# A change to a kernel

A Trainium2 kernel in raw Bass. Each change is traced through the code before it is run; then its result is given, and at the end why.

## The inputs

The reference program's inputs, by name, type and shape:

~~~text
x: float32 [4, 512, 512]
ctx_2048: float32 [4, 1024, 512]
mask_BxS2_bf1: bool [4, 1024]
L0_attn_wq_comp: float32 [512, 128]
L0_attn_wq_up: float32 [128, 2048]
L0_attn_wk: float32 [512, 128]
L0_attn_wv: float32 [512, 128]
L0_attn_q_norm_w: float32 [128]
L0_attn_k_norm_w: float32 [128]
L0_attn_sink_logit: float32 [16]
L0_attn_out_w1: float32 [4, 512, 512]
L0_attn_out_w2: float32 [2048, 512]
L0_xattn_Wq: float32 [512, 512]
L0_xattn_Wk: float32 [512, 128]
L0_xattn_Wv: float32 [512, 128]
L0_xattn_Wo: float32 [512, 512]
L0_ffn_w_gate: float32 [2048, 512]
L0_ffn_w_up: float32 [2048, 512]
L0_ffn_w_down: float32 [512, 2048]
~~~

## The kernel

This version passes the check below. Parts that the changes do not touch are left out, as marked.

~~~python
import concourse.bass as bass
from concourse import mybir
from contextlib import ExitStack
F32 = mybir.dt.float32
F32R = mybir.dt.float32r
BF16 = mybir.dt.bfloat16
U8 = mybir.dt.uint8
U32 = mybir.dt.uint32
ALU = mybir.AluOpType
ACT = mybir.ActivationFunctionType
AXX = mybir.AxisListType.X
P = 128
B, T, D = 4, 512, 512
DC = D // P
TILES = B * T // P
# ... lines 16 to 19 left out
STEPS = TILES * GROUPS
# ... lines 21 to 25 left out
F = 2048
FFN_CHUNKS = 24
MAGIC = 1.5 * 2.0 ** 23
# ... lines 29 to 37 left out
class CrossFetch:
    def __init__(self, nc, stack, shared, ctx_t, wq, wk, wv):
        def sem(name):
            return stack.enter_context(nc.semaphore("x_" + name))
# ... lines 42 to 61 left out
def decoder_layer(nc, ins, out):
# ... lines 63 to 66 left out
    with ExitStack() as stack:
        shared = stack.enter_context(nc.sbuf_tensor("shared", [P, 9216], F32))
        ident = stack.enter_context(nc.sbuf_tensor("ident", [P, P], F32))
        ident_bf = stack.enter_context(nc.sbuf_tensor("ident_bf", [P, P], BF16))
# ... lines 71 to 80 left out
        phase_self_attention(nc, ins["x"].rearrange("b t d -> (b t) d"), x1, ins["L0_attn_wq_comp"], ins["L0_attn_wq_up"],
                             ins["L0_attn_wk"], ins["L0_attn_wv"], ins["L0_attn_q_norm_w"], ins["L0_attn_k_norm_w"],
                             ins["L0_attn_sink_logit"], ins["L0_attn_out_w1"], ins["L0_attn_out_w2"],
                             ins["c_rope"], ins["c_window"], ins["c_ident"], shared, w_mean, ident, ident_bf, rows, x1_stored,
# ... lines 85 to 88 left out
        phase_feed_forward(nc, x2, out.rearrange("b t d -> (b t) d"), ins["c_had"], shared, ident, ident_bf, x2_stored, w_mean,
                           ffn_quant, ffn_in, ffn_x, ffn_x_in, hq_first, first_max)
def phase_self_attention(nc, x_rows, x1_rows, wq_comp, wq_up, wk, wv, q_norm_w, k_norm_w, sink,
                         w1t, w2, c_rope, c_window, c_ident, shared, w_mean, ident, ident_bf, rows, x1_stored, ffn_w, ffn_quant, ffn_total, fetch):
    with ExitStack() as stack:
        def sb(name, shape, dt=F32):
            return stack.enter_context(nc.sbuf_tensor("a_" + name, shape, dt))
        def ps(name, shape=(P, 512)):
            return stack.enter_context(nc.psum_tensor("a_" + name, list(shape), F32))
        sems = []
        def sem(name):
            sems.append(stack.enter_context(nc.semaphore("a_" + name)))
            return sems[-1]
# ... lines 102 to 218 left out
        def tile_of(c, ahead):
            return (c + ahead) // 4 if (c + ahead) % 4 == 0 and 0 <= (c + ahead) // 4 < TILES else None
# ... lines 221 to 244 left out
        def _(sp):
# ... lines 246 to 291 left out
            for c in range(STEPS + 4):
# ... lines 293 to 307 left out
                if c == 57:
                    sp.wait_ge(qckT_made, TILES)
                    fetch.late(sp, x1_rows)
                if c % 4 == 3 and 0 <= (c - 7) // 4 < TILES:
# ... lines 312 to 314 left out
                    if t + XR1 < TILES:
                        load_x(t + XR1)
        @block.scalar
        def _(act):
# ... lines 319 to 328 left out
            act.activation(ident_bf[:, :], ident[:, :], ACT.Copy).then_inc(round_ready, 1)
# ... lines 330 to 333 left out
            for c in CS:
# ... lines 335 to 367 left out
                if 0 <= c - 24 < FFN_CHUNKS:
# ... lines 369 to 371 left out
                    act.activation(f_raw[:, k % 2, :], f_raw[:, k % 2, :], ACT.Copy, scale=f_scale[:, k // 8:k // 8 + 1], bias=MAGIC)\
# ... lines 373 to 412 left out
        def _(dve):
            dve.memset(half_neg[:, :], -0.5).then_inc(const_ready, 1)
            dve.memset(f_clip[:, :], MAGIC + 1.0).then_inc(const_ready, 1)
            dve.wait_ge(const_in, 96)
            dve.tensor_tensor(out=qk_w[:, :], in0=norm_w[:, 0, :], in1=norm_w[:, 1, :], op=ALU.mult).then_inc(const_ready, 1)
            dve.tensor_scalar(neg_sinks[:, :], sinks[:, :], -1.0, None, ALU.mult).then_inc(const_ready, 1)
            dve.wait_ge(const_ready, 4)
            def split_part(m):
                dve.wait_ge(part_hi_ready, m + 1)
                dve.tensor_tensor(out=parts[m][2], in0=raw_part(m), in1=parts[m][1].bitcast(F32), op=ALU.subtract)\
                    .then_inc(part_lo_ready, 1)
            for c in CS:
                t = tile_of(c, 9)
                if t is not None:
# ... lines 427 to 431 left out
                    dve.tensor_scalar(ln_var[:, :], mv[:, 1:2], EPS_LN, None, ALU.add).then_inc(var_ready, 1)
                t = tile_of(c, 8)
                if t is not None:
                    dve.wait_ge(rstd_ready, t + 1)
                    dve.tensor_scalar(ln_bias[:, :], mv[:, 0:1], ln_rstd[:, :], -1.0, ALU.mult, ALU.mult).then_inc(bias_ready, 1)
                for m in {-7: (0, 1, 2), -4: (3, 4), -3: (5, 6)}.get(c, ()):
                    split_part(m)
                if 0 <= c - 25 < FFN_CHUNKS:
                    k = c - 25
                    dve.wait_ge(f_clip_ready, k + 1)
                    dve.tensor_scalar(f_quant[:, k % 4, :], f_quant[:, k % 4, :], 2.0, 1.0, ALU.min, ALU.subtract).then_inc(f_quant_ready, 1)
                t = tile_of(c, 6)
                if t is not None:
                    dve.wait_ge(hT_hi_ready, t + 1)
                    dve.tensor_tensor(out=hT_lo[:, :, :], in0=ps_front[:, :].rearrange("p (a b) -> p a b", a=DC),
                                      in1=hT_hi[:, :, :].bitcast(F32), op=ALU.subtract).then_inc(hT_lo_ready, 1)
                t = tile_of(c, 5)
                if t is not None:
                    dve.wait_ge(k_ss_ready, t + 1)
                    dve.tensor_scalar(k_ss[:, 1:2], k_ss[:, 0:1], 1.0 / P, EPS_RMS, ALU.mult, ALU.add).then_inc(k_eps_ready, 1)
                t = tile_of(c, 3)
                if t is not None:
                    dve.wait_ge(qckT_hi_ready, 2 * t + 2)
                    dve.tensor_tensor(out=qcT_lo[:, t % 2, :], in0=ps_front[:, 0:P], in1=qcT_hi[:, t % 2, :].bitcast(F32),
                                      op=ALU.subtract).then_inc(qckT_lo_ready, 1)
                    cols = slice(t % TPB * P, t % TPB * P + P)
                    dve.tensor_tensor(out=kT_lo[:, cols], in0=ps_front[:, P:2 * P], in1=kT_hi[:, cols].bitcast(F32),
                                      op=ALU.subtract).then_inc(qckT_lo_ready, 1)
                if c % 4 == 3 and 0 <= (c - 7) // 4 < TILES:
# ... lines 461 to 464 left out
                    dve.tensor_tensor(out=x1[:, t % 2, :], in0=ps_out[:, :], in1=xt[:, t % XR1, :], op=ALU.add).then_inc(x1_ready, 1)
                for m in merged_heads(c):
                    dve.wait_ge(w12_hi_ready, m + 1)
                    dve.tensor_tensor(out=w12_lo[:, m, :], in0=merge_bank(m), in1=w12_hi[:, m, :].bitcast(F32), op=ALU.subtract)\
                        .then_inc(w12_lo_ready, 1)
                if 0 <= c < STEPS:
# ... lines 471 to 478 left out
                    for j in range(G1):
                        dve.tensor_scalar(neg_max[:, c % 2, j:j + 1], s_max[:, c % 2, j:j + 1], neg_r[:, c % 4, j:j + 1],
                                          neg_sinks[:, G1 * g + j:G1 * g + j + 1], ALU.mult, ALU.min).then_inc(neg_max_ready, 1)
                if 0 <= c - 2 < STEPS:
                    k = c - 2
                    dve.wait_ge(aT_hi_ready, k + 1)
                    dve.tensor_tensor(out=aT_lo[:, k % 2, :], in0=ps_a[:, :], in1=aT_hi[:, k % 2, :].bitcast(F32), op=ALU.subtract)\
                        .then_inc(aT_lo_ready, 1)
                if 0 <= c + 1 < STEPS:
                    k = c + 1
                    dve.wait_ge(q_r_ready, k + 1)
                    dve.tensor_scalar(neg_r[:, k % 4, :], q_r[:, k % 4, :], -1.0, None, ALU.mult).then_inc(neg_r_ready, 1)
                    dve.wait_ge(qT_hi_ready, k + 1)
                    dve.tensor_tensor(out=qT_lo[:, k % 2], in0=ps_qT[:, :].rearrange("p (a b) -> p a b", a=G1),
                                      in1=qT_hi[:, k % 2].bitcast(F32), op=ALU.subtract).then_inc(qT_lo_ready, 1)
                if 0 <= c - 1 < STEPS:
# ... lines 495 to 498 left out
                    dve.tensor_tensor(out=pT_own[:, :].rearrange("p (a b) -> p a b", a=G1), in0=ps_pT[:, :].rearrange("p (a b) -> p a b", a=G1),
                                      in1=own_part, op=ALU.mult).then_inc(pT_own_ready, 1)
                    if len(blocks(k // 4)) == 2:
                        dve.tensor_tensor(out=pT_prev[:, :].rearrange("p (a b) -> p a b", a=G1), in0=ps_pT[:, :].rearrange("p (a b) -> p a b", a=G1),
                                          in1=prev_part, op=ALU.mult).then_inc(pT_prev_ready, 1)
                if 0 <= c + 2 < STEPS:
                    k = c + 2
                    dve.wait_ge(q_sq_ready, k + 1)
                    dve.tensor_reduce(out=q_ss[:, k % 2, :], in_=q_sq[:, :, :], axis=AXX, op=ALU.add).then_inc(q_ss_ready, 1)
                    dve.wait_ge(q_ss_ready, k + 1)
                    dve.tensor_scalar(q_ss[:, k % 2, :], q_ss[:, k % 2, :], P * EPS_RMS, None, ALU.add).then_inc(q_eps_ready, 1)
                    if 0 <= c < FFN_CHUNKS:
                        dve.wait_ge(f_abs_in[c % 4], 16 * (c // 4 + 1))
                        dve.tensor_reduce(out=f_part[:, c:c + 1], in_=f_abs[:, c % 4, :], axis=AXX, op=ALU.add,
                                          apply_absolute_value=True).then_inc(f_part_ready, 1)
                    if c in (8, 16, 24):
                        m = c // 8 - 1
                        dve.wait_ge(f_part_ready, 8 * m + 8)
                        dve.tensor_reduce(out=f_sum[:, m:m + 1], in_=f_part[:, 8 * m:8 * m + 8], axis=AXX, op=ALU.add).then_inc(f_sum_ready, 1)
                    if c in (14, 22, 30):
                        m = c // 8 - 1
                        dve.wait_ge(f_all_in, 16 * (m + 1))
                        dve.tensor_reduce(out=f_total[:, m:m + 1], in_=f_all[:, m, :], axis=AXX, op=ALU.add).then_inc(f_total_ready, 1)
                        dve.wait_ge(f_total_ready, m + 1)
                        dve.tensor_scalar(w_mean[:, m:m + 1], f_total[:, m:m + 1], 1.0 / (D * F), EPS_Q, ALU.mult, ALU.max)\
# ... lines 524 to 530 left out
        def _(pool):
            pool.wait_ge(const_ready, 4)
            pool.wait_ge(const_in, 96)
            def rotate(x, tmp, n4, heads, mul_ready, count, rope_ready):
# ... lines 535 to 537 left out
                pool.tensor_tensor(out=tmp[:, :, 0, :], in0=x[:, :, 0:ROT], in1=cos, op=ALU.mult).then_inc(mul_ready, 1)
                pool.tensor_tensor(out=tmp[:, :, 1, 0:32], in0=x[:, :, 32:64], in1=nsin, op=ALU.mult).then_inc(mul_ready, 1)
                pool.tensor_tensor(out=tmp[:, :, 1, 32:64], in0=x[:, :, 0:32], in1=psin, op=ALU.mult).then_inc(mul_ready, 1)
                pool.wait_ge(mul_ready, count)
                pool.tensor_tensor(out=x[:, :, 0:ROT], in0=tmp[:, :, 0, :], in1=tmp[:, :, 1, :], op=ALU.add).then_inc(rope_ready, 1)
            for c in CS:
# ... lines 544 to 547 left out
                if 0 <= c + 2 < STEPS:
# ... lines 549 to 552 left out
                    pool.tensor_tensor(out=q_sq[:, :, :], in0=q[:, k % 2], in1=q[:, k % 2], op=ALU.mult).then_inc(q_sq_ready, 1)
# ... lines 554 to 556 left out
                if t is not None:
# ... lines 558 to 562 left out
                    pool.tensor_tensor(out=qck[:, P:], in0=qck[:, P:], in1=qk_w[:, :], op=ALU.mult).then_inc(k_w_ready, 1)
                if 0 <= c < STEPS:
                    g = c % 4
                    pool.wait_ge(neg_max_ready, 4 * c + 4)
                    pool.tensor_tensor(out=sink_arg[:, c % 2, :], in0=neg_max[:, c % 2, :], in1=sinks[:, G1 * g:G1 * g + G1],
                                       op=ALU.add).then_inc(sink_arg_ready, 1)
                    pool.wait_ge(sink_exp_ready, c + 1)
                    pool.wait_ge(exp_ready, 4 * c + 4)
                    pool.tensor_tensor(out=den[:, c % 2, :], in0=row_sum[:, c % 2, :], in1=sink_exp[:, c % 2, :], op=ALU.add)\
                        .then_inc(den_ready, 1)
                    pool.wait_ge(inv_ready, c + 1)
                    pool.tensor_tensor(out=p[:, c % 2, :, :], in0=p[:, c % 2, :, :],
                                       in1=inv_den[:, c % 2, :].unsqueeze(2).to_broadcast([P, G1, P]), op=ALU.mult).then_inc(p_ready, 1)
# ... lines 576 to 730 left out
def phase_cross_attention(nc, x1_rows, x2_rows, ctx_t, mask, wo, c_slopes, c_slope_cols, c_key_rows, c_max_rows, shared, ident, rows, x1_stored,
                          x2_stored, fetch, ffn_quant, ffn_in, ffn_x, ffn_x_in, hq_first, first_max):
    with ExitStack() as stack:
        def sb(name, shape, dt=F32):
            return stack.enter_context(nc.sbuf_tensor("x_" + name, shape, dt))
        def ps(name, shape):
            return stack.enter_context(nc.psum_tensor("x_" + name, list(shape), F32))
        sems = []
        def sem(name):
            sems.append(stack.enter_context(nc.semaphore("x_" + name)))
            return sems[-1]
# ... lines 742 to 830 left out
        def jobs_until(name, part, batch):
            return finished.index((name, part, batch)) + 1
# ... lines 833 to 845 left out
        def _(sp):
# ... lines 847 to 895 left out
            for j in range(2):
                sp.wait_ge(x1_stored[j], 16 * (TILES // 2))
# ... lines 898 to 958 left out
        def _(act):
# ... lines 960 to 975 left out
            def evacuate(name, i, b):
# ... lines 977 to 982 left out
                if name == "Q":
                    if b and i == 0:
                        act.wait_ge(q_spread[3], queries_spread(3, b - 1))
                    elif b or i == 3:
# ... lines 987 to 1005 left out
            for i in range(TPB):
                act.wait_ge(first_norm_made, i + 1)
                bank = (ps_a[:, 0, :], ps_a[:, 1, :], ps_o[0][:, :], ps_o[1][:, :])[i]
                act.activation(hT[:, :, i * P:(i + 1) * P], bank.rearrange("p (c n) -> p c n", c=DC), ACT.Copy)\
# ... lines 1010 to 1023 left out
            for c, r in UNITS:
# ... lines 1025 to 1057 left out
                if (c, r) == (HEADS, 0):
                    act.wait_ge(first_max_ready, 3)
                    act.activation(first_row, first_row, ACT.Copy, scale=first_max[:, 2:3], bias=MAGIC).then_inc(first_round_ready, 1)
# ... lines 1061 to 1063 left out
                if work:
# ... lines 1065 to 1067 left out
                    elif r < 2:
# ... lines 1069 to 1071 left out
        def _(dve):
            dve.memset(half_neg[:, :], -0.5).then_inc(half_ready, 1)
            dve.memset(eps[:, :], EPS_LN).then_inc(half_ready, 1)
            dve.memset(clip_bias[:, :], MAGIC + QB - 1.0).then_inc(half_ready, 1)
# ... lines 1076 to 1081 left out
            def biases(b):
                dve.wait_ge(rstd_ready, b + 1)
                for i in range(TPB):
                    dve.tensor_scalar(ln_bias[:, i:i + 1], mv[:, i, 0:1], ln_rstd[:, i:i + 1], -1.0, ALU.mult, ALU.mult)\
                        .then_inc(bias_ready, 1)
            def first_mask_to_row():
                dve.wait_ge(mask_in, 16)
                for j in range(2):
                    dve.tensor_scalar(mask_row[32 * j:32 * j + 1, :], mask_u8[32 * j:32 * j + 1, j * 512:(j + 1) * 512],
                                       MASKED, MASKED, ALU.mult, ALU.subtract).then_inc(mask_ready, 1)
# ... lines 1092 to 1094 left out
            def evacuate(name, i, b):
                done = jobs_until(name, i, b)
                dve.wait_ge(job_made, done)
                if name == "K":
                    dve.wait_ge(job_hi_ready, highs_until[(name, i, b)])
                    cols = slice(i * 512, (i + 1) * 512)
                    dve.tensor_tensor(out=k_lo[:, cols], in0=ps_j[:, :], in1=k_hi[:, cols].bitcast(F32), op=ALU.subtract)\
                        .then_inc(job_read, 1)
                if name == "Q":
                    dve.wait_ge(job_hi_ready, highs_until[(name, i, b)])
                    dve.scalar_tensor_tensor(out=q_lo[:, :], in0=ps_j[:, :], scalar=QSCALE, in1=q_hi[:, :].bitcast(F32),
                                             op0=ALU.mult, op1=ALU.subtract).then_inc(job_read, 1)
                if name == "V":
                    dve.wait_ge(job_hi_ready, highs_until[(name, i, b)])
                    at = V[:, b % 2, 4 * i:4 * i + 4, :, :]
                    dve.tensor_tensor(out=at[:, :, :, DH:2 * DH],
                                      in0=ps_j[:, :].rearrange("p (t g d) -> p t g d", g=GX, d=DH),
                                      in1=at[:, :, :, 0:DH].bitcast(F32), op=ALU.subtract).then_inc(job_read, 1)
                if name == "out":
                    residual(ps_j, TPB * b + i)
            def residual(bank, k):
                dve.wait_ge(res_in[k % 3], 16 * (k // 3 + 1))
                dve.tensor_tensor(out=x1t[:, k % 3, :], in0=bank[:, :], in1=x1t[:, k % 3, :], op=ALU.add).then_inc(job_read, 1)
            def last_residual(bank, i):
# ... lines 1119 to 1123 left out
                dve.tensor_tensor(out=last_rows(i), in0=bank, in1=last_rows(i), op=ALU.add).then_inc(job_read, 1)
# ... lines 1125 to 1135 left out
            def numerator(k):
                j, G = k % HPG, k // HPG
                dve.wait_ge(o_copied, k + 1)
                dve.tensor_tensor(out=num[j * DH:(j + 1) * DH, G % 2, :], in0=ps_o[k % 2][0:DH, :], in1=pv_lo, op=ALU.add)\
                    .then_inc(num_ready, 1)
            def inverse(G, k):
                if k == 0:
                    dve.wait_ge(den_copied, HPG * (G + 1))
                part = den[:, G % 2, k * P:(k + 1) * P]
                dve.reciprocal(part, part).then_inc(inv_ready, 1)
# ... lines 1146 to 1150 left out
            def first_k(i):
# ... lines 1152 to 1154 left out
                dve.tensor_tensor(out=k_lo[:, cols], in0=ps_b[:, i, :], in1=k_hi[:, cols].bitcast(F32), op=ALU.subtract)\
# ... lines 1156 to 1169 left out
            def first_q_lo(i):
                hi, lo = q_stage(i, 0)
                dve.wait_ge(first_q_hi_ready, i + 1)
                dve.scalar_tensor_tensor(out=lo, in0=(ps_j[:, :], ps_x[:, :])[i], scalar=QSCALE, in1=hi.bitcast(F32),
                                         op0=ALU.mult, op1=ALU.subtract).then_inc(first_q_ready, 1)
            dve.wait_ge(first_q_made, 1)
            for j in range(2):
                dve.wait_ge(first_heads_hi_ready, j + 1)
                dve.scalar_tensor_tensor(out=Q[2 * DH:3 * DH, j, :], in0=ps_j[j * DH:(j + 1) * DH, :], scalar=QSCALE,
                                         in1=Q[0:DH, j, :].bitcast(F32), op0=ALU.mult, op1=ALU.subtract).then_inc(first_heads_lo_ready, 1)
            first_q_lo(0)
            for c, r in UNITS:
# ... lines 1182 to 1198 left out
                if r == 2 and 0 <= c + 1 < HEADS:
                    dve.wait_ge(max_made, c + 2)
                    dve.tensor_tensor(out=Q[ROWS:ROWS + 7, (c + 1) % HX, :].rearrange("a (j n) -> a j n", j=TPB),
                                      in0=ps_x[0:7, 0:P].unsqueeze(1).to_broadcast([7, TPB, P]),
                                      in1=max_places.rearrange("a (j n) -> a j n", j=TPB), op=ALU.mult).then_inc(max_row_ready, 1)
# ... lines 1204 to 1209 left out
                if c == HEADS - 1 and r >= 2:
# ... lines 1211 to 1213 left out
                    dve.tensor_tensor(out=p_lo[:, v % 3, blocks], in0=p[:, v % 3, blocks], in1=p_hi[:, r, blocks].bitcast(F32), op=ALU.subtract)\
# ... lines 1215 to 1222 left out
                if (c, r) == (HEADS - 2, 0):
                    dve.wait_ge(first_rstd_ready, 1)
                    dve.tensor_scalar(ln_bias[:, 0:1], mv[:, 0, 0:1], ln_rstd[:, 0:1], -1.0, ALU.mult, ALU.mult).then_inc(first_bias_ready, 1)
                if (c, r) == (HEADS - 1, 2):
# ... lines 1227 to 1230 left out
                    dve.tensor_scalar(first_max[:, 1:2], first_max[:, 0:1], EPS_Q, 1.0 / QB, ALU.max, ALU.mult).then_inc(first_max_ready, 1)
# ... lines 1232 to 1249 left out
        def _(pool):
            def deviations(b):
                pool.wait_ge(mv_ready, TPB * (b + 1))
                pool.tensor_tensor(out=ln_var[:, :], in0=mv[:, :, 1], in1=eps[:, :], op=ALU.add).then_inc(var_ready, 1)
                pool.wait_ge(var_ready, b + 1)
                pool.tensor_tensor(out=ln_rstd[:, :], in0=ln_var[:, :], in1=half_neg[:, :], op=ALU.pow).then_inc(rstd_ready, 1)
            def normalise(G):
# ... lines 1257 to 1260 left out
                pool.tensor_tensor(out=aT[:, G % (GX + 1), :], in0=num[:, G % 2, :], in1=den[:, G % 2, :], op=ALU.mult).then_inc(aT_ready, 1)
# ... lines 1262 to 1271 left out
            for c, r in UNITS:
                v, b, hh = 4 * c + r, c // HX, c % HX
                if 0 <= c < HEADS and v != 4 * HEADS - 2:
# ... lines 1275 to 1280 left out
                    pool.tensor_tensor(out=p_lo[:, v % 3, blocks], in0=p[:, v % 3, blocks], in1=p_hi[:, r, blocks].bitcast(F32), op=ALU.subtract)\
# ... lines 1282 to 1286 left out
                if (c, r) == (HEADS - 3, 1):
                    pool.wait_ge(first_mv_ready, 1)
                    pool.tensor_tensor(out=ln_var[:, 0:1], in0=mv[:, 0, 1:2], in1=eps[:, 0:1], op=ALU.add).then_inc(first_var_ready, 1)
# ... lines 1290 to 1293 left out
            G = HEADS // HPG - 1
            pool.wait_ge(num_ready, HEADS)
            pool.wait_ge(job_made, jobs_until("out", 3, (G - GX - 1) // GX))
            for k in range(TPB):
                cols = slice(k * P, (k + 1) * P)
                pool.wait_ge(inv_ready, 4 * G + k + 1)
                pool.tensor_tensor(out=aT[:, G % (GX + 1), cols], in0=num[:, G % 2, cols], in1=den[:, G % 2, cols], op=ALU.mult).then_inc(aT_ready, 1)
        @block.tensor
        def _(pe):
# ... lines 1303 to 1328 left out
            for i in range(TPB):
                bank = (ps_a[:, 0, :], ps_a[:, 1, :], ps_o[0][:, :], ps_o[1][:, :])[i]
                pe.wait_ge(h_ready, i + 1)
                for a in range(DC):
                    last = pe.transpose(bank[:, a * P:(a + 1) * P], xt[:, i, a * P:(a + 1) * P], ident[:, :])
# ... lines 1334 to 1345 left out
            for c, r in UNITS:
# ... lines 1347 to 1395 left out
                if 0 <= w < 4 * HEADS:
# ... lines 1397 to 1406 left out
                    bank = ps_o[kw % 2]
                    if w < 4 * HEADS - 2:
                        pe.wait_ge(lo_ready, w + 1)
                    elif w == 4 * HEADS - 2:
# ... lines 1411 to 1414 left out
                    for j in range(2):
                        vs = V[:, bw % 2, 2 * rw + j, gw, :]
                        pe.matmul(bank[0:ROWS, :], vs, p_hi[:, rw, j], start=(rw == 0 and j == 0), stop=False)
                        last = pe.matmul(bank[0:ROWS, :], vs, p_lo[:, w % 3, j], start=False, stop=(rw == 3 and j == 1))
# ... lines 1419 to 1430 left out
                for k, i in last_out.get((c, r), ()):
                    G = GX * (B - 1) + k
# ... lines 1433 to 1451 left out
            G = HEADS // HPG - 1
# ... lines 1453 to 1456 left out
QB = 128.0
HB = 256
XR = 8
NQ = TILES * 4
def phase_feed_forward(nc, x2_rows, out_rows, c_had, shared, ident, ident_bf, x2_stored, w_mean, ffn_quant, ffn_in, ffn_x, ffn_x_in, hq_first, first_max):
    with ExitStack() as stack:
        def sb(name, shape, dt=F32):
            return stack.enter_context(nc.sbuf_tensor("f_" + name, shape, dt))
        def ps(name, shape, dt=F32):
            return stack.enter_context(nc.psum_tensor("f_" + name, list(shape), dt))
        sems = []
        def sem(name):
            sems.append(stack.enter_context(nc.semaphore("f_" + name)))
            return sems[-1]
# ... lines 1471 to 1473 left out
        wg = shared[:, 0:4096].bitcast(BF16).rearrange("p (c n) -> p c n", c=DC)
        wu = shared[:, 4096:8192].bitcast(BF16).rearrange("p (c n) -> p c n", c=DC)
        wd = sb("wd", [P, FC, D], BF16)
        warm = sb("warm", [P, 1])
        x_rest = sb("x_rest", [P, XR - 2, D])
        xt = ffn_x + [x_rest[:, j, :] for j in range(XR - 2)]
        y_out = sb("y_out", [P, 2, D])
        stats = sb("stats", [P, 6])
        mv = sb("mv", [P, 2])
        ln_var = sb("ln_var", [P, 1])
        ln_rstd = sb("ln_rstd", [P, 1])
        ln_bias = sb("ln_bias", [P, 1])
        h = sb("h", [P, D])
        h_max = sb("h_max", [P, 3])
        hr = sb("hr", [P, D])
        clip_bias = sb("clip_bias", [P, 1])
        hq = sb("hq", [P, D], BF16)
        gate_scale = sb("gate_scale", [P, 2])
        up_scale = sb("up_scale", [P, 4, 2])
        hqT = sb("hqT", [P, 2, DC, P], BF16)
        gate = sb("gate", [P, 2, 512])
        f = sb("f", [P, 2, F])
        fC = sb("fC", [P, 1024])
        fB = sb("fB", [P, 3, F])
        zr = sb("zr", [P, 2, F])
        fA = sb("fA", [P, F])
        fT_hi = sb("fT_hi", [P, 2, 4, P], F32R)
        fT_lo = sb("fT_lo", [P, 2, 4, P], F32R)
        z_half = sb("z_half", [P, 2])
        z_max = sb("z_max", [P, 4])
        z_deq = sb("z_deq", [P, 4])
        zq = sb("zq", [P, F], BF16)
        zqT = sb("zqT", [P, 2, 8, P], BF16)
        ps_g = ps("ps_g", (P, 512))
        ps_u = ps("ps_u", (P, 512))
        ps_t = [ps(f"ps_t{k}", (P, 512)) for k in range(2)]
# ... lines 1510 to 1515 stand in the diff
        const_ready, had_ready = sem("const_ready"), sem("had_ready")
        stats_ready, mv_ready, var_ready, rstd_ready, ln_bias_ready, h_ready, h_max_ready = (
            sem(n) for n in ("stats_ready", "mv_ready", "var_ready", "rstd_ready", "ln_bias_ready", "h_ready",
                             "h_max_ready"))
        hr_ready, hq_ready, hqT_made, hqT_ready, scale_ready = (
            sem(n) for n in ("hr_ready", "hq_ready", "hqT_made", "hqT_ready", "scale_ready"))
        gate_ready, up_ready, silu_ready, f_ready, fC_ready, fA_ready, fB_ready = (
            sem(n) for n in ("gate_ready", "up_ready", "silu_ready", "f_ready", "fC_ready", "fA_ready", "fB_ready"))
# ... lines 1524 to 1535 stand in the diff
                eng.wait_ge(fA_ready, 4 * n + q)
            a = f[:, n % 2, q * 512:(q + 2) * 512].rearrange("p (u s n) -> p u s n", u=2, s=2)
            o = fC[:, :].rearrange("p (u s n) -> p u s n", u=2, s=2)
            eng.tensor_tensor(out=o[:, :, 0, :], in0=a[:, :, 0, :], in1=a[:, :, 1, :], op=ALU.add).then_inc(fC_ready, 1)
            eng.tensor_tensor(out=o[:, :, 1, :], in0=a[:, :, 0, :], in1=a[:, :, 1, :], op=ALU.subtract).then_inc(fC_ready, 1)
            eng.wait_ge(fC_ready, 4 * n + q + 2)
            if n >= 1:
                eng.wait_ge(fB_ready, 2 * n)
            eng.tensor_tensor(out=fA[:, q * 512:(q + 1) * 512], in0=fC[:, 0:512], in1=fC[:, 512:], op=ALU.add).then_inc(fA_ready, 1)
            eng.tensor_tensor(out=fA[:, (q + 1) * 512:(q + 2) * 512], in0=fC[:, 0:512], in1=fC[:, 512:], op=ALU.subtract)\
                .then_inc(fA_ready, 1)
        def between_halves(eng, n, half):
            eng.wait_ge(fA_ready, 4 * (n + 1))
            if n >= 3:
                eng.wait_ge(fT_made, 4 * (n - 2))
            eng.tensor_tensor(out=fB[:, n % 3, half * 1024:(half + 1) * 1024], in0=fA[:, 0:1024], in1=fA[:, 1024:],
                               op=ALU.subtract if half else ALU.add).then_inc(fB_ready, 1)
        stack.callback(clear_semaphores, nc, sems + ffn_in + ffn_x_in + x2_stored)
        block = stack.enter_context(nc.Block())
        @block.sync
        def _(sp):
            for n in range(2, XR):
                sp.dma_start(xt[n], x2_rows[n * P:(n + 1) * P, :]).then_inc(x_in[n], 16)
            sp.dma_start(wd[:, :, :], ffn_quant[2].rearrange("p (c n) -> p c n", c=FC)).then_inc(ffn_in[2], 16)
            for n in range(TILES):
                sp.wait_ge(out_ready, n + 1)
                sp.dma_start(out_rows[n * P:(n + 1) * P, :], y_out[:, n % 2, :]).then_inc(stored[n % 2], 16)
                if n + XR < TILES:
                    if n + XR > TPB * (B - 1):
                        sp.wait_ge(x2_stored[(n + XR) % 3], 16 * 5)
                    sp.dma_start(xt[n % XR], x2_rows[(n + XR) * P:(n + XR + 1) * P, :]).then_inc(x_in[n % XR], 16)
            for j in range(2):
                sp.wait_ge(stored[j], 16 * (TILES // 2))
        @block.scalar
        def _(act):
            act.dma_start(had_raw[:, :, :], c_had.rearrange("p (a n) -> p a n", a=2)).then_inc(had_in, 16)
            act.wait_ge(const_ready, 2)
            act.activation(warm[:, :], half_neg[:, :], ACT.Silu)
# ... lines 1574 to 1580 stand in the diff
                    .then_inc(zq_ready, 1)
            for c in steps:
                i, n = c % 4, c // 4
                if c == 5:
                    act.wait_ge(had_in, 16)
                    act.activation(had[:, :, :], had_raw[:, :, :], ACT.Copy).then_inc(had_ready, 1)
                if quarter(c, 10):
                    act.wait_ge(fT_made, c - 9)
                    if quarter(c, 12):
# ... lines 1590 to 1596 stand in the diff
                        act.wait_ge(down_ready, 4 * (m - 1) + 2)
                    act.activation(zqT[:, 0], ps_q[:, :, :], ACT.Copy, bias=1.0 - QB).then_inc(zqT_ready, 1)
                if quarter(c, 0):
                    act.wait_ge(gate_ready, c + 1)
                    act.wait_ge(scale_ready, 3 * (n + 1))
                    if c >= 2:
                        act.wait_ge(f_ready, c - 1)
                    act.activation(gate[:, c % 2, :], ps_g[:, :], ACT.Silu, scale=gate_scale[:, n % 2:n % 2 + 1])\
                        .then_inc(silu_ready, 1)
                if i == 1 and 1 <= n + 1 < TILES:
                    m = n + 1
                    act.wait_ge(ln_bias_ready, m)
                    if m >= 2:
                        act.wait_ge(h_max_ready, 3 * (m - 1))
                    act.activation(h[:, :], xt[m % XR], ACT.Identity, scale=ln_rstd[:, :], bias=ln_bias[:, :])\
                        .then_inc(h_ready, 1)
                if i == 2 and 1 <= n + 1 < TILES:
                    m = n + 1
                    act.wait_ge(h_max_ready, 3 * m)
                    act.wait_ge(h_ready, m)
                    act.activation(hr[:, :], h[:, :], ACT.Copy, scale=h_max[:, 2:3], bias=MAGIC).then_inc(hr_ready, 1)
                    act.wait_ge(hr_ready, m)
# ... lines 1619 to 1631 stand in the diff
                    act.wait_ge(zr_ready, 4 * (m + 1))
                    act.wait_ge(z_max_ready, 4 * (m + 1))
                    quantise(m, 0)
        @block.vector
# ... lines 1636 to 1643 stand in the diff
                    if m >= 2:
                        dve.wait_ge(stored[m % 2], 16 * (m // 2))
                    dve.scalar_tensor_tensor(out=y_out[:, m % 2, :], in0=ps_d[:, :], scalar=z_deq[:, m % 4:m % 4 + 1],
                                             in1=xt[m % XR], op0=ALU.mult, op1=ALU.add).then_inc(out_ready, 1)
                if i == 0 and n in range(TILES):
                    if n >= 2:
                        dve.wait_ge(silu_ready, 4 * (n - 1))
                    row_max = h_max[:, 1:2] if n else first_max[:, 1:2]
                    dve.tensor_scalar(gate_scale[:, n % 2:n % 2 + 1], row_max, w_mean[:, 0:1], None, ALU.mult)\
                        .then_inc(scale_ready, 1)
                    dve.tensor_scalar(up_scale[:, n % 4, 0:1], row_max, w_mean[:, 1:2], F ** -0.5, ALU.mult, ALU.mult)\
                        .then_inc(scale_ready, 1)
                    dve.wait_ge(scale_ready, 3 * n + 2)
                    dve.tensor_scalar(up_scale[:, n % 4, 1:2], up_scale[:, n % 4, 0:1], QB, None, ALU.mult)\
                        .then_inc(scale_ready, 1)
                if i == 1 and quarter(c, 13) or i == 3 and quarter(c, 15):
                    m, half = (c - 13) // 4, i // 2
                    dve.wait_ge(zr_ready, 4 * m + 2 * half + 2)
                    dve.tensor_reduce(out=z_half[:, half:half + 1], in_=zr[:, m % 2, half * 1024:(half + 1) * 1024], axis=AXX,
                                      op=ALU.max, apply_absolute_value=True).then_inc(z_half_ready, 1)
                    if half:
                        dve.wait_ge(z_half_ready, 2 * m + 2)
                        dve.tensor_scalar(z_max[:, 0:1], z_half[:, 0:1], z_half[:, 1:2], up_scale[:, m % 4, 0:1], ALU.max, ALU.mult)\
                            .then_inc(z_max_ready, 1)
                        dve.wait_ge(z_max_ready, 4 * m + 1)
                        dve.tensor_scalar(z_max[:, 1:2], z_max[:, 0:1], EPS_Q, None, ALU.max).then_inc(z_max_ready, 1)
                        dve.wait_ge(z_max_ready, 4 * m + 2)
# ... lines 1671 to 1680 stand in the diff
                    between_halves(dve, n - 1, 0)
                    between_halves(dve, n - 1, 1)
                if i == 2 and quarter(c, 18):
                    m = (c - 18) // 4
# ... lines 1685 to 1691 stand in the diff
                        dve.wait_ge(z_made, c - 11)
                    dve.tensor_tensor(out=fT_lo[:, c % 2], in0=ps_t[c % 2][:, :].rearrange("p (a n) -> p a n", a=4),
                                      in1=fT_hi[:, c % 2].bitcast(F32), op=ALU.subtract).then_inc(fT_lo_ready, 1)
                if i == 1 and 1 <= n + 1 < TILES:
                    m = n + 1
                    dve.wait_ge(rstd_ready, m)
                    dve.tensor_scalar(ln_bias[:, :], mv[:, 0:1], ln_rstd[:, :], -1.0, ALU.mult, ALU.mult).then_inc(ln_bias_ready, 1)
                if i == 2 and 1 <= n + 1 < TILES:
                    m = n + 1
                    dve.wait_ge(h_ready, m)
                    dve.tensor_reduce(out=h_max[:, 0:1], in_=h[:, :], axis=AXX, op=ALU.max, apply_absolute_value=True)\
                        .then_inc(h_max_ready, 1)
                    dve.wait_ge(h_max_ready, 3 * m - 2)
                    dve.tensor_scalar(h_max[:, 1:2], h_max[:, 0:1], EPS_Q, 1.0 / QB, ALU.max, ALU.mult).then_inc(h_max_ready, 1)
                    dve.wait_ge(h_max_ready, 3 * m - 1)
                    dve.reciprocal(h_max[:, 2:3], h_max[:, 1:2]).then_inc(h_max_ready, 1)
                if i == 3 and 0 <= n + 1 < TILES:
                    m = n + 1
                    dve.wait_ge(hqT_made, m + 1)
                    if m >= 2:
                        dve.wait_ge(up_ready, 4 * (m - 1))
                    dve.tensor_scalar(hqT[:, m % 2], ps_q[:, 0:DC, :], 1.0 - QB, None, ALU.add).then_inc(hqT_ready, 1)
                if i == 3 and n + 2 < TILES:
                    m = n + 2
                    dve.wait_ge(x_in[m % XR], 16 * (m // XR + 1))
                    dve.bn_stats(out=stats[:, :], in_=xt[m % XR]).then_inc(stats_ready, 1)
                    dve.wait_ge(stats_ready, m)
                    dve.bn_aggr(out=mv[:, :], in_=stats[:, :]).then_inc(mv_ready, 1)
                    dve.wait_ge(mv_ready, m)
                    dve.tensor_scalar(ln_var[:, :], mv[:, 1:2], EPS_LN, None, ALU.add).then_inc(var_ready, 1)
                if quarter(c, 0):
                    dve.wait_ge(up_ready, c + 1)
                    dve.wait_ge(silu_ready, c + 1)
                    if n >= 2:
                        dve.wait_ge(fC_ready, 4 * (n - 2) + 2 * (i // 2) + 2)
                    dve.tensor_tensor(out=f[:, n % 2, i * 512:(i + 1) * 512], in0=ps_u[:, :], in1=gate[:, c % 2, :], op=ALU.mult)\
                        .then_inc(f_ready, 1)
        @block.gpsimd
        def _(pool):
            pool.wait_ge(const_ready, 2)
            for c in steps:
                i, n = c % 4, c // 4
                if i == 0 and 1 <= n + 1 < TILES:
                    pool.wait_ge(var_ready, n + 1)
                    pool.tensor_tensor(out=ln_rstd[:, :], in0=ln_var[:, :], in1=half_neg[:, :], op=ALU.pow).then_inc(rstd_ready, 1)
                if i == 0 and quarter(c, 4) and n - 1 not in VECTOR_TILES:
                    between_quarters(pool, n - 1, 2)
                if i == 1 and quarter(c, 5) and n - 1 not in VECTOR_TILES:
                    between_halves(pool, n - 1, 0)
                    between_halves(pool, n - 1, 1)
                if i == 2 and quarter(c, 2):
                    between_quarters(pool, n, 0)
        @block.tensor
        def _(pe):
            for c in steps:
# ... lines 1747 to 1750 left out
                if quarter(c, 10):
                    m, j = quarter(c, 10)
                    pe.wait_ge(fB_ready, 2 * m + j // 2 + 1)
                    if quarter(c, 12):
                        pe.wait_ge(fT_lo_ready, c - 11)
                    for a in range(4):
                        last = pe.transpose(ps_t[c % 2][:, a * P:(a + 1) * P], fB[:, m % 3, (4 * j + a) * P:(4 * j + a + 1) * P],
                                            ident[:, :])
                    last.then_inc(fT_made, 1)
                if i == 3 and 0 <= n + 1 < TILES:
                    m = n + 1
                    if m:
                        pe.wait_ge(hq_ready, m)
                    if m >= 5:
                        pe.wait_ge(zqT_ready, 2 * (m - 4))
                    for a in range(DC):
                        last = pe.transpose(ps_q[:, a, :], (hq if m else hq_first)[:, a * P:(a + 1) * P], ident_bf[:, :])
                    last.then_inc(hqT_made, 1)
                if quarter(c, 0):
                    pe.wait_ge(hqT_ready, n + 1)
                    cols = slice(i * 512, (i + 1) * 512)
                    if c >= 1:
                        pe.wait_ge(silu_ready, c)
                    for k in range(DC):
                        last = pe.matmul(ps_g[:, :], hqT[:, n % 2, k, :], wg[:, k, cols], start=(k == 0), stop=(k == DC - 1))
                    last.then_inc(gate_ready, 1)
                    if c >= 1:
                        pe.wait_ge(f_ready, c)
                    for k in range(DC):
                        last = pe.matmul(ps_u[:, :], hqT[:, n % 2, k, :], wu[:, k, cols], start=(k == 0), stop=(k == DC - 1))
                    last.then_inc(up_ready, 1)
                if quarter(c, 11):
                    k = c - 11
                    pe.wait_ge(fT_lo_ready, k + 1)
                    if k == 0:
                        pe.wait_ge(had_ready, 1)
                    if k >= 2:
                        pe.wait_ge(zr_ready, k - 1)
                    for s in range(2):
                        for part in (fT_hi, fT_lo):
                            for a in range(2):
                                last = pe.matmul(ps_z[c % 2][:, s * HB:(s + 1) * HB], part[:, (c - 1) % 2, 2 * s + a, :], had[:, a, :],
                                                 start=(part is fT_hi and a == 0), stop=(part is fT_lo and a == 1))
# ... lines 1794 to 1806 stand in the diff
                    pe.wait_ge(zqT_ready, 2 * m + j // 2 + 1)
                    if m == 0 and j == 0:
                        pe.wait_ge(ffn_in[2], 16)
                    if j == 0 and m >= 1:
                        pe.wait_ge(out_ready, m)
                    for a in range(4):
                        last = pe.matmul(ps_d[:, :], zqT[:, j // 2, 4 * (j % 2) + a, :], wd[:, 4 * j + a, :],
                                         start=(j == 0 and a == 0), stop=(j == 3 and a == 3))
                    last.then_inc(down_ready, 1)
def shape_constants():
    import numpy as np
    f = np.float32
    inv = f(1.0) / f(10000.0) ** (np.arange(0, ROT, 2, dtype=f) / f(ROT))
    ang = np.arange(T, dtype=f)[:, None] * inv[None, :].astype(f)
    cos, sin = np.cos(ang).astype(f), np.sin(ang).astype(f)
    rope = np.stack([cos, cos, -sin, sin], axis=1)
    q, j = np.arange(P)[:, None], np.arange(P)[None, :]
    window = np.concatenate([np.where(j > q, 0, BIG), np.where(j <= q, 0, BIG), j >= q, j < q], axis=1).astype(f)
    m = (f(2.0 ** (-8.0 / HX)) ** np.arange(1, HX + 1, dtype=f)).astype(f)
    m_hi = (m.view(np.uint32) & np.uint32(0xFFFFF000)).view(f)
    slopes = np.stack([m_hi, m - m_hi, np.ones_like(m)] + 4 * [np.zeros_like(m)])
    last = np.arange(S, dtype=f) - (S - 1)
    key_rows = np.stack([last, last, np.zeros_like(last)] + 4 * [-np.ones_like(last)])
    max_rows = np.concatenate([np.ones((3, T), dtype=f), np.repeat(np.eye(TPB, dtype=f), P, axis=1)])
    had = np.ones((1, 1), dtype=f)
    for _ in range(8):
        had = np.block([[had, had], [had, -had]])
    had = np.ascontiguousarray(had.reshape(2, P, HB).transpose(1, 0, 2)).reshape(P, 2 * HB)
    return {"c_had": had, "c_slopes": slopes, "c_key_rows": key_rows, "c_max_rows": max_rows,
            "c_slope_cols": np.ascontiguousarray(slopes[0:4].T).reshape(1, -1), "c_rope": np.ascontiguousarray(rope), "c_window": window, "c_ident": np.eye(P, dtype=f)}
def kernel(**inputs):
    import numpy as np
    import concourse.bacc as bacc
    from concourse.bass_utils import run_bass_kernel_spmd
    axes = {"ctx_2048": (0, 2, 1), "L0_attn_out_w1": (0, 2, 1), "L0_ffn_w_gate": (1, 0), "L0_ffn_w_up": (1, 0),
            "L0_ffn_w_down": (1, 0)}
# ... lines 1843 to 1853 left out
~~~

## The check

Each version is built for the chip and then run in the instruction-level simulator with its race detector on. The run must end, and the outputs must be finite and agree with the reference within bounds. A version can fail by a data race, a semaphore race, a deadlock, NaN or inf, wrong values, a read of memory that it has not written, or a refusal by the build. The simulator fills memory that was never written with NaN and refuses most reads of bytes that still belong to an earlier tile. The race detector takes semaphore waits and drains, with what follows from them, as order. Queue order serves between TensorE's matmuls and transposes, except in the row-tile case below; on another engine it does not order a compute instruction's write after an earlier compute instruction's read, whatever the distance. It also counts as data races, when nothing orders them, two engines on one PSUM bank and 32-partition quadrant, reads included; two matmuls from different row tiles of one tiling mode into one bank and quadrant; and two Pool instructions in which different Q7 cores both read or both write the same 16 partitions, the cores being counted from each operand's start partition. A wait on an engine's compute instruction covers its earlier compute instructions. Most reads of SBUF or PSUM bytes last written under another tensor's name are refused, padding included.

## Change 1, to the kernel above

~~~diff
--- before.py
+++ after.py
@@ -1510,6 +1510,7 @@
         ps_z = [ps(f"ps_z{k}", (P, 512)) for k in range(2)]
         ps_q = ps("ps_q", (P, 8, P), BF16)
         ps_d = ps("ps_d", (P, 512))
+        ps_last = ps_g[:, :].bitcast(BF16).rearrange("p (a n) -> p a n", a=8)
         had_in = sem("had_in")
         x_in = ffn_x_in + [sem(f"x_in{j}") for j in range(2, XR)]
         stored = [sem(f"stored{j}") for j in range(2)]
@@ -1524,12 +1525,19 @@
         fT_made, fT_hi_ready, fT_lo_ready, z_made, zr_ready, z_half_ready, z_max_ready = (
             sem(n) for n in ("fT_made", "fT_hi_ready", "fT_lo_ready", "z_made", "zr_ready", "z_half_ready",
                              "z_max_ready"))
+        half_round_ready, half_zq_ready = sem("half_round_ready"), sem("half_zq_ready")
         z_round_ready, zq_ready, zqT_made, zqT_ready, down_ready, out_ready = (
             sem(n) for n in ("z_round_ready", "zq_ready", "zqT_made", "zqT_ready", "down_ready", "out_ready"))
         steps = range(-1, NQ + 22)
         def quarter(c, lag):
             return divmod(c - lag, 4) if 0 <= c - lag < NQ else None
         VECTOR_TILES = (0, TILES - 1)
+        LAST = TILES - 4
+        VECTOR_HALVES = tuple(range(LAST, TILES))
+        def own_halves(m):
+            return 2 * m - len([k for k in VECTOR_HALVES if k < m])
+        def vector_halves(m):
+            return len([k for k in VECTOR_HALVES if k < m])
         def between_quarters(eng, n, q):
             eng.wait_ge(f_ready, 4 * n + q + 2)
             if n or q:
@@ -1574,7 +1582,7 @@
             def quantise(m, half):
                 part = zr[:, m % 2, half * 1024:(half + 1) * 1024]
                 act.activation(part, part, ACT.Copy, scale=z_max[:, 3:4], bias=MAGIC).then_inc(z_round_ready, 1)
-                act.wait_ge(z_round_ready, 2 * m + half + 1)
+                act.wait_ge(z_round_ready, own_halves(m) + half + 1)
                 if m >= 1:
                     act.wait_ge(zqT_made, 2 * (m - 1) + half + 1)
                 act.activation(zq[:, half * 1024:(half + 1) * 1024], part, ACT.Relu, scale=-1.0, bias=clip_bias[:, :])\
@@ -1590,7 +1598,7 @@
                         act.wait_ge(z_made, c - 11)
                     act.activation(fT_hi[:, c % 2], ps_t[c % 2][:, :].rearrange("p (a n) -> p a n", a=4), ACT.Copy)\
                         .then_inc(fT_hi_ready, 1)
-                if i == 1 and quarter(c, 17):
+                if i == 1 and quarter(c, 17) and (c - 17) // 4 < LAST:
                     m = (c - 17) // 4
                     act.wait_ge(zqT_made, 2 * m + 1)
                     if m >= 1:
@@ -1619,13 +1627,15 @@
                     if m >= 2:
                         act.wait_ge(hqT_made, m)
                     act.activation(hq[:, :], hr[:, :], ACT.Relu, scale=-1.0, bias=clip_bias[:, :]).then_inc(hq_ready, 1)
-                if i == 0 and quarter(c, 16):
+                if i == 0 and quarter(c, 16) and (c - 16) // 4 not in VECTOR_HALVES:
                     quantise((c - 16) // 4, 1)
                 if quarter(c, 11):
                     m, j = quarter(c, 11)
                     act.wait_ge(z_made, c - 10)
                     if m >= 2:
-                        act.wait_ge(zq_ready, 2 * (m - 1))
+                        act.wait_ge(zq_ready, own_halves(m - 1))
+                    if m - 2 in VECTOR_HALVES:
+                        act.wait_ge(half_zq_ready, vector_halves(m - 1))
                     act.activation(zr[:, m % 2, j * 512:(j + 1) * 512], ps_z[c % 2][:, :], ACT.Copy).then_inc(zr_ready, 1)
                 if i == 3 and quarter(c, 15):
                     m = (c - 15) // 4
@@ -1636,8 +1646,20 @@
         def _(dve):
             dve.memset(half_neg[:, :], -0.5).then_inc(const_ready, 1)
             dve.memset(clip_bias[:, :], MAGIC + QB - 1.0).then_inc(const_ready, 1)
+            def quantise(m):
+                part = zr[:, m % 2, 1024:2048]
+                dve.wait_ge(z_max_ready, 4 * (m + 1))
+                dve.tensor_scalar(part, part, z_max[:, 3:4], MAGIC, ALU.mult, ALU.add).then_inc(half_round_ready, 1)
+                dve.wait_ge(half_round_ready, vector_halves(m) + 1)
+                dve.wait_ge(zqT_made, 2 * m)
+                dve.tensor_scalar(zq[:, 1024:2048], part, MAGIC + QB - 1.0, 0.0, ALU.subtract, ALU.min).then_inc(half_zq_ready, 1)
             for c in steps:
                 i, n = c % 4, c // 4
+                if i == 1 and quarter(c, 17) and (c - 17) // 4 >= LAST:
+                    m = (c - 17) // 4
+                    dve.wait_ge(zqT_made, 2 * m + 1)
+                    dve.wait_ge(down_ready, 4 * (m - 1) + 2)
+                    dve.tensor_scalar(zqT[:, 0], ps_q[:, :, :], 1.0 - QB, None, ALU.add).then_inc(zqT_ready, 1)
                 if i == 1 and quarter(c, 21):
                     m = (c - 21) // 4
                     dve.wait_ge(down_ready, 4 * (m + 1))
@@ -1671,10 +1693,14 @@
                         dve.reciprocal(z_max[:, 2:3], z_max[:, 1:2]).then_inc(z_max_ready, 1)
                         dve.wait_ge(z_max_ready, 4 * m + 3)
                         if m >= 1:
-                            dve.wait_ge(z_round_ready, 2 * m)
+                            dve.wait_ge(z_round_ready, own_halves(m))
+                        if m - 1 in VECTOR_HALVES:
+                            dve.wait_ge(half_round_ready, vector_halves(m))
                         dve.tensor_scalar(z_max[:, 3:4], z_max[:, 2:3], up_scale[:, m % 4, 1:2], None, ALU.mult)\
                             .then_inc(z_max_ready, 1)
                         dve.tensor_scalar(z_deq[:, m % 4:m % 4 + 1], z_max[:, 1:2], w_mean[:, 2:3], 1.0 / QB, ALU.mult, ALU.mult)
+                if i == 0 and quarter(c, 16) and (c - 16) // 4 in VECTOR_HALVES:
+                    quantise((c - 16) // 4)
                 if i == 0 and quarter(c, 4) and n - 1 in VECTOR_TILES:
                     between_quarters(dve, n - 1, 2)
                 if i == 1 and quarter(c, 5) and n - 1 in VECTOR_TILES:
@@ -1685,7 +1711,11 @@
                     dve.wait_ge(zqT_made, 2 * m + 2)
                     if m >= 1:
                         dve.wait_ge(down_ready, 4 * m)
-                    dve.tensor_scalar(zqT[:, 1], ps_q[:, :, :], 1.0 - QB, None, ALU.add).then_inc(zqT_ready, 1)
+                    if m in VECTOR_HALVES:
+                        dve.tensor_scalar(zqT[:, 1], ps_last, -1.0, 1.0 - QB, ALU.mult, ALU.add).then_inc(zqT_ready, 1)
+                    else:
+                        dve.tensor_scalar(zqT[:, 1], ps_last if m >= LAST else ps_q[:, :, :], 1.0 - QB, None, ALU.add)\
+                            .then_inc(zqT_ready, 1)
                 if quarter(c, 10):
                     dve.wait_ge(fT_hi_ready, c - 9)
                     if quarter(c, 12):
@@ -1794,13 +1824,19 @@
                     last.then_inc(z_made, 1)
                 if i == 0 and quarter(c, 16) or i == 1 and quarter(c, 17):
                     m = n - 4
-                    pe.wait_ge(zq_ready, 2 * m + i + 1)
+                    if i and m in VECTOR_HALVES:
+                        pe.wait_ge(half_zq_ready, vector_halves(m) + 1)
+                    else:
+                        pe.wait_ge(zq_ready, own_halves(m) + i + 1)
                     if i == 0:
                         pe.wait_ge(hqT_ready, min(n + 1, TILES))
+                    elif m < LAST:
+                        pe.wait_ge(zqT_ready, 2 * m + 1)
                     else:
-                        pe.wait_ge(zqT_ready, 2 * m + 1)
+                        pe.wait_ge(silu_ready, NQ)
+                    bank = ps_last if i and m >= LAST else ps_q
                     for a in range(8):
-                        last = pe.transpose(ps_q[:, a, :], zq[:, (8 * i + a) * P:(8 * i + a + 1) * P], ident_bf[:, :])
+                        last = pe.transpose(bank[:, a, :], zq[:, (8 * i + a) * P:(8 * i + a + 1) * P], ident_bf[:, :])
                     last.then_inc(zqT_made, 1)
                 if quarter(c, 17):
                     m, j = quarter(c, 17)
~~~

### Trace

1. The hunks, in order.
 - `ps_last`: a BF16 view [P, 8, P] of `ps_g`'s bank.
 - Two semaphores, plus `LAST`, `VECTOR_HALVES`, `own_halves` and `vector_halves`.
 - ACT `quantise`: its wait on `z_round_ready` is recounted.
 - ACT evacuation of `zqT[:, 0]` is limited to m < LAST.
 - ACT `quantise(m, 1)` is limited to tiles outside `VECTOR_HALVES`; the `zr` overwrite waits are recounted.
 - DVE gains `quantise(m)` and the evacuation of `zqT[:, 0]`.
 - The waits before `z_max[:, 3:4]` are split; DVE `quantise` is called at i == 0.
 - `zqT[:, 1]` is read from `ps_last`, with a sign flip.
 - PE: waits are recounted, and the second-half transposes go to `ps_last`.

2. Constants. TILES = 4·512/128 = 16 and NQ = 64, so LAST = 12 and VECTOR_HALVES = (12, 13, 14, 15). own_halves(12) = 24, (13) = 25, (14) = 26, (15) = 27. vector_halves(12..15) = 0, 1, 2, 3. Tile m ≥ 12 has its z_max at c = 15+4m, its second quantise at 16+4m, its first evacuation at 17+4m and its second at 18+4m. `steps` ends at 85; tile 15's output comes at c = 81, so every stage fits.

3. Are the values the same? The old form is `Relu(-part + MAGIC + 127)` = max(127 - v, 0), and after +(1-128) this is -min(v, 127). The new form is `min(part - (MAGIC+127), 0)` = min(v-127, 0); `zqT` is then -1 times that, minus 127, again -min(v, 127). MAGIC+127 is an integer below 2^24, so the immediate is exact. The range is about -255 to 0, integers that bf16 holds exactly. The rounding step multiplies and then adds rather than fusing the two; this can move only values nearly on a tie by one quantum. The first half of those tiles stays in the old ACT form and its evacuation adds 1-QB without a flip, which matches. Values agree.

4. Are the operands legal? `ps_g` is 512 fp32, 2 KiB; as BF16 it is 1024 elements, [8, 128]. A transpose writes the input dtype, `zq` is BF16, and runs of 128 are even and aligned. The DVE reads one PSUM input and writes SBUF. `z_max[:, 3:4]` is a fp32 pointer scalar from partition 0, like `part`. `ps_last` keeps `ps_g`'s tensor name.

5. Counts of `z_round_ready` and `zq_ready`. Tiles 0..11 give 24. Tile 12 gives only the half-0 increment: 25; ACT waits own_halves(12)+0+1 = 25. Tile 13: 26 against 25+1. Tile 15: 28 against 28. PE i = 0 waits `zq_ready` 25 for tile 12 and 28 for tile 15; i = 1 waits `half_zq_ready` 1..4. All match.

6. Can ACT overwrite `zr` too early? At m = 14 the slot is that of tile 12. ACT waits `zq_ready` own_halves(13) = 25, which includes tile 12's half, and `half_zq_ready` vector_halves(13) = 1, the DVE's read of `part`. At m = 13 the slot held tile 11: own_halves(12) = 24, and 11 is not in the tuple. At m = 15: 26 and 2. Closed.

7. Does the DVE's `zq[:, 1024:2048]` write meet a reader? It waits `zqT_made` 2m; at m = 12 that is 24, the second transposes of tile 11, which themselves followed ACT's write. In-place `part`: the writer ACT was awaited with `zr_ready` 4m+4 before the reduce; the reduce is awaited by `z_half_ready`, and the round is followed by a wait on `half_round_ready` vector_halves(m)+1. The Trainium skill warns that the Vector engine's drain does not make a same-engine read after write safe; that wait provides it.

8. `z_max[:, 3:4]` for m = 13 waits `z_round_ready` 25 and, since 12 is in the tuple, `half_round_ready` 1. Both readers of tile 12's scale are covered. For m = 12 the count is 24, with no DVE reader yet.

9. Bank `ps_g`. The last gate matmul is c = 63 and ACT's Silu reads it, raising `silu_ready` to 64. PE at c = 65 waits `silu_ready` NQ = 64 before writing `ps_last`. For tile 13 at c = 69, the previous reader is the DVE at c = 66; PE waits `half_zq_ready` 2, raised by the DVE at c = 68, later in its queue, and a wait covers an engine's earlier instructions. Nothing else touches that bank by then, and the Trainium skill's PSUM page makes the bank, not the address, the unit of collision; the bank's two parties are thus ordered.

10. Bank `ps_q`. Tile 12's first transposes at c = 64 wait `hqT_ready` 16 and `zq_ready` 25. The last reader is the DVE at c = 62 (tile 11, second half). `zq_ready` 25 follows ACT's wait on `z_max_ready` 52, raised by the DVE at c = 63, so the read is finished. Tile 13 at c = 68: the reader is now the DVE at c = 65; `zq_ready` 26 follows `z_max_ready` 56 from c = 67. The dropped PE wait on `zqT_ready` 2m+1 guarded only a reuse of `ps_q` that no longer occurs. The ACT-to-DVE move leaves no open pair.

11. Are `zqT` slots safe? Slot 0 waits `down_ready` 4(m-1)+2, the two groups of four matmuls of tile m-1 that read it; slot 1 waits 4m. `zqT_ready` is raised by ACT and the DVE up to 24: ACT's 23 precedes PE's second transposes of tile 11, which precede the DVE's 24. From 25 on, only the DVE raises it, in queue order. No mixed increment can stand in for another.

12. Does the DVE's new early wait make a cycle? At c = 65 it waits `zqT_made` 25. PE at c = 64 needs `fT_lo_ready` 54 (DVE c = 63), `zr_ready` 52 (ACT c = 62), `zq_ready` 25 (ACT c = 63) and `fB_ready` 28 (tile 13, Pool, c = 57). All are earlier than the DVE's c = 65. `down_ready` 46 comes at PE c = 62. PE at c = 65 then needs `half_zq_ready` 1 (DVE c = 64), `fT_lo_ready` 55 (DVE c = 64), `zqT_ready` 25 and `out_ready` 12 (both DVE c = 65); that output waits `down_ready` 48, raised by PE at c = 64. ACT at c = 67 waits `half_zq_ready` 1. Last trip, tile 15: the DVE at c = 76 waits `zqT_made` 30, from PE c = 73; at 77 it waits 31, from PE c = 76. No cycle. Lines 1747 to 1750 of PE are not printed.

13. The new semaphores come from `sem`, so they join the list that is cleared. No SBUF or PSUM is added.

14. Weighing. The riskiest new access is the transposes into `ps_g`'s bank; `pe.wait_ge(silu_ready, NQ)` closes the first, `half_zq_ready` the later ones. No fault is found, so the forecast is a pass, with residual doubt in unprinted lines.

Verdict before the run: it passes the check (chance of passing: 90 in 100).

### Result

The version passed the check. It also gave the right result on a Trainium2 chip.

## Why change 1 passed

A near version failed with a semaphore race:

~~~text
SemaphoreRace: Activation (I-18387) waits for semaphore $150 f_z_round_ready >= 25, which can be met by DVE (I-19475) (incremented it to 25) and also by Activation (I-18385) (incremented it to 26): on hardware the wait may pass after either.
~~~

From that version to this one (the hunks that bear on the fault; 3 others are left out):

~~~diff
--- before.py
+++ after.py
@@ -1526,4 +1526,5 @@
             sem(n) for n in ("fT_made", "fT_hi_ready", "fT_lo_ready", "z_made", "zr_ready", "z_half_ready",
                              "z_max_ready"))
+        half_round_ready, half_zq_ready = sem("half_round_ready"), sem("half_zq_ready")
         z_round_ready, zq_ready, zqT_made, zqT_ready, down_ready, out_ready = (
             sem(n) for n in ("z_round_ready", "zq_ready", "zqT_made", "zqT_ready", "down_ready", "out_ready"))
@@ -1534,4 +1535,8 @@
         LAST = TILES - 4
         VECTOR_HALVES = tuple(range(LAST, TILES))
+        def own_halves(m):
+            return 2 * m - len([k for k in VECTOR_HALVES if k < m])
+        def vector_halves(m):
+            return len([k for k in VECTOR_HALVES if k < m])
         def between_quarters(eng, n, q):
             eng.wait_ge(f_ready, 4 * n + q + 2)
@@ -1578,5 +1583,5 @@
                 part = zr[:, m % 2, half * 1024:(half + 1) * 1024]
                 act.activation(part, part, ACT.Copy, scale=z_max[:, 3:4], bias=MAGIC).then_inc(z_round_ready, 1)
-                act.wait_ge(z_round_ready, 2 * m + half + 1)
+                act.wait_ge(z_round_ready, own_halves(m) + half + 1)
                 if m >= 1:
                     act.wait_ge(zqT_made, 2 * (m - 1) + half + 1)
@@ -1643,8 +1650,8 @@
                 part = zr[:, m % 2, 1024:2048]
                 dve.wait_ge(z_max_ready, 4 * (m + 1))
-                dve.tensor_scalar(part, part, z_max[:, 3:4], MAGIC, ALU.mult, ALU.add).then_inc(z_round_ready, 1)
-                dve.wait_ge(z_round_ready, 2 * m + 2)
+                dve.tensor_scalar(part, part, z_max[:, 3:4], MAGIC, ALU.mult, ALU.add).then_inc(half_round_ready, 1)
+                dve.wait_ge(half_round_ready, vector_halves(m) + 1)
                 dve.wait_ge(zqT_made, 2 * m)
-                dve.tensor_scalar(zq[:, 1024:2048], part, MAGIC + QB - 1.0, 0.0, ALU.subtract, ALU.min).then_inc(zq_ready, 1)
+                dve.tensor_scalar(zq[:, 1024:2048], part, MAGIC + QB - 1.0, 0.0, ALU.subtract, ALU.min).then_inc(half_zq_ready, 1)
             for c in steps:
                 i, n = c % 4, c // 4
~~~

The easiest break was the semaphore shared by two quantising engines. From tile 12 ACT rounds half 0 and the DVE rounds half 1, and both start once `z_max_ready` reaches 4(m+1), with nothing ordering one round after the other.

In the near version both incremented `z_round_ready`. After 24 from tiles 0 to 11, ACT waited for 2·12+0+1 = 25 to know its own round was done. The message shows the DVE's increment taking the count to 25 and ACT's to 26, so that wait could pass before ACT's in-place round had finished. The rule comes from the message: a wait that different increments can meet is a race. The near version also shared `zq_ready` in the same way; the message does not name it.

Here the DVE's two steps increment `half_round_ready` and `half_zq_ready`, and `own_halves(m) + half + 1` counts ACT alone: 25 for tile 12, 28 for tile 15. Every consumer of both halves waits on both counters: the `z_max[:, 3:4]` rewrite for tile 13 needs 25 and 1, the `zr` overwrite for tile 14 needs `zq_ready` 25 and `half_zq_ready` 1. `zqT_ready` stays shared but ordered: ACT's 23 precedes the PE transposes that the DVE's 24 awaits, and from 25 only the DVE increments it.

The trace in hindsight. The forecast was right. Step 5 decided it by matching each wait to its increments, with steps 6 and 8 finding both counters at the consumers of both halves. Step 5 counted values without saying why ACT and the DVE need separate counters; step 11 applied that test only to `zqT_ready`. Step 12 left PE lines unprinted, and step 3 left near-tie rounding open; the passing run settles both for this test's inputs, and the chip run gave the right result too.

To carry over. When part of one engine's counted work moves to another engine, check whether both still increment one semaphore with nothing ordering them; if so, a count that either one's increment can meet no longer says whose work is done. With split counters, check that each consumer of both parts waits on both.
